# A change to a kernel

A Trainium2 kernel in raw Bass. Each change is traced through the code before it is run; then its result is given, and at the end why.

## The inputs

From the reference program:

~~~python
kernel_name = 'mk_flamingo_gated_d1_seqx_r4_ea1c3d'
~~~

The reference program's inputs, by name, type and shape:

~~~text
x: float32 [8, 256, 512]
ctx_2048: float32 [8, 256, 512]
g_xattn: float32 [1]
g_ffn: float32 [1]
L0_ffn_w1: float32 [2048, 512]
L0_ffn_b1: float32 [2048]
L0_ffn_w2: float32 [512, 2048]
L0_ffn_b2: float32 [512]
~~~

## The kernel

This version passes the check below. Parts that the changes do not touch are left out, as marked.

~~~python
from contextlib import ExitStack
import concourse.bass as bass
from concourse import mybir
F32 = mybir.dt.float32
BF16 = mybir.dt.bfloat16
F16 = mybir.dt.float16
ACT = mybir.ActivationFunctionType
ALU = mybir.AluOpType
AX = mybir.AxisListType
P = 128
B, S, D = 8, 256, 512
H, HD = 16, 32
INNER = 2048
NT = S // P
NC = D // P
NI = INNER // P
NN = INNER // 512
PAIRS = H // 2
GROUPS = H // 4
# ... lines 20 to 31 stand in the diff
EPS_RMS = 1e-6
EPS_Q = 1e-5
QMAX = 127.0
ROUND16 = 1536.0
class Batch:
    def __init__(self, n, half, parity):
        self.n, self.half, self.par = n, half, parity
def hold(eng, passed, sem, value):
    eng.wait_ge(sem, value)
    if not isinstance(value, int):
        eng.sem_inc(passed, 1)
class Chain:
    def __init__(self, eng, passed, sem):
        self.passed = passed
# ... lines 46 to 52 left out
    def hold(self):
        hold(self.eng, self.passed, self.sem, self.base + self.count)
    def link(self, ins):
        self.mark(ins)
        self.hold()
def pipeline(eng, step, chain=None):
    step(Batch(0, 0, 0), attn=True, ffn=False, prep=True)
    rounds = (B - 2) // 2
    before = chain.count if chain else 0
# ... lines 62 to 72 left out
def build(nc, x, ctxT, ctx, g_xattn, g_ffn, w1T, b1, w2T, b2, out):
    with ExitStack() as stack:
        def sb(name, shape, dt=F32):
            return stack.enter_context(nc.sbuf_tensor(name, shape, dt))
        def sem(name):
            return stack.enter_context(nc.semaphore(name))
        ident_f = sb("ident_f", [P, P])
        ident_b = sb("ident_b", [P, P], BF16)
        ident_h = sb("ident_h", [P, P], F16)
        ones_f = sb("ones_f", [P, P])
        mask = sb("mask", [P, P], BF16)
        minus_half = sb("minus_half", [P, 2])
# ... lines 85 to 90 left out
        b2_gated = sb("b2_gated", [P, D])
# ... lines 92 to 94 left out
        mag = sb("mag", [P, 2])
        w_scale = sb("w_scale", [P, 2])
        inv_w = sb("inv_w", [P, 1])
# ... lines 98 to 102 left out
        q_stack = [sb(f"q_stack{i}", [P, H, S], F16) for i in range(2)]
        exp_scale = [sb(f"exp_scale{i}", [P, 1]) for i in range(2)]
        x_mid = [sb(f"x_mid{i}", [P, NT, D]) for i in range(2)]
# ... lines 106 to 114 left out
        kh = sb("kh", [P, NC, S], F16)
        kl = sb("kl", [P, NC, S], F16)
        qh = sb("qh", [P, NC, S], F16)
        ql = sb("ql", [P, NC, S], F16)
        neg_max = sb("neg_max", [P, NT, H])
# ... lines 120 to 126 stand in the diff
        mv_y = sb("mv_y", [P, NT, 2])
        w_y = sb("w_y", [P, NT])
        gain_y = sb("gain_y", [P, NT])
        xc = sb("xc", [P, NT, D])
        amax_y = sb("amax_y", [P, NT])
        lim_y = sb("lim_y", [P, NT])
        inv_y = sb("inv_y", [P, NT])
        qs_y = sb("qs_y", [P, NT])
        dq_y = sb("dq_y", [P, NT])
        inv_dq = sb("inv_dq", [P, NT])
        rest_dq = sb("rest_dq", [P, NT])
        dq_parts = sb("dq_parts", [P, NT, 3, 3], BF16)
        dq_partsT = sb("dq_partsT", [BIAS, NT, P], BF16)
        y_int = sb("y_int", [P, NT, D], F16)
        yT = sb("yT", [P, NC, NT, P], F16)
        h = [sb(f"h{t}", [P, INNER]) for t in range(NT)]
        junk = sb("junk", [P, INNER], BF16)
        ssq = sb("ssq", [P, NT])
# ... lines 145 to 150 left out
        dq_h = sb("dq_h", [P, NT])
        h_int = [sb(f"h_int{t}", [P, INNER], F16) for t in range(NT)]
        hT = [sb(f"hT{t}", [P, NI, P], F16) for t in range(NT)]
        y_out = [sb(f"y_out{t}", [P, D]) for t in range(NT)]
# ... lines 155 to 161 stand in the diff
        dq_ps = ps_f[1][0:BIAS, 256:384].bitcast(BF16).rearrange("p (t q) -> p t q", q=P)
        o_group = ps_f[1][:, :].rearrange("p (t h e) -> p t h e", t=NT, e=2 * HD)
        consts_made = sem("consts_made")
        pick_made = sem("pick_made")
# ... lines 166 to 170 left out
        mag_added = sem("mag_added")
        mag_spread = sem("mag_spread")
        b1_split = sem("b1_split")
        b1_placed = sem("b1_placed")
        scales_made = sem("scales_made")
        b2_done = sem("b2_done")
# ... lines 177 to 188 left out
        qh_ready = sem("qh_ready")
        ql_ready = sem("ql_ready")
# ... lines 191 to 196 left out
        scores_used = sem("scores_used")
        max_split = sem("max_split")
        max_turned = sem("max_turned")
        max_ready = sem("max_ready")
        shifted_ready = sem("shifted_ready")
        exp_done = sem("exp_done")
        probs_ready = sem("probs_ready")
        pv_ready = sem("pv_ready")
        oT_ready = sem("oT_ready")
        o_ready = sem("o_ready")
        att_ready = sem("att_ready")
        mid_ready = sem("mid_ready")
        stats_y = sem("stats_y")
        gain_y_ready = sem("gain_y_ready")
        y_int_ready = sem("y_int_ready")
        lim_y_ready = sem("lim_y_ready")
        dq_split = sem("dq_split")
        bias_ready = sem("bias_ready")
        mid_gated = sem("mid_gated")
        y_turned = sem("y_turned")
        yT_ready = sem("yT_ready")
        up_ready = sem("up_ready")
        gelu_done = sem("gelu_done")
        ssq_done = sem("ssq_done")
# ... lines 221 to 226 left out
        passed = {e: sem(f"passed_{e}") for e in ("sp", "pool", "dve")}
# ... lines 228 to 237 left out
        def _(sp):
# ... lines 239 to 281 left out
            for part in range(1, 3):
                rows = slice(3 * part, 3 * part + 3)
# ... lines 284 to 294 left out
            def step(b, attn, ffn, prep):
                nxt = Batch(b.n + 1, b.half + b.par, 1 - b.par)
# ... lines 297 to 313 left out
        def _(pool):
# ... lines 315 to 330 left out
            pool.memset(ones_f[:], 1.0).then_inc(consts_made, 1)
            pool.memset(v_aug[:], 1.0).then_inc(consts_made, 1)
            order.link(pool.memset(minus_half[:], -0.5))
            def copy_v(b):
                hold(pool, passed['pool'], v_loaded, 16 * (b.n + 1))
                if isinstance(b.n, int) and b.n == 0:
                    pool.wait_ge(consts_made, 6)
                    hold(pool, passed['pool'], tanh_done, 1)
                else:
                    hold(pool, passed['pool'], pv_ready, PAIRS * b.n)
                pool.tensor_scalar(v_aug[:, :, :, 0:HD], v_in[:], tanhs[:, 0:1], 0.0,
                                   ALU.mult, ALU.add).then_inc(v_ready, 1)
            def norm1(n):
                hold(pool, passed['pool'], stats_q, n + 1)
                pool.tensor_tensor(rstd_q[:], var_q[:], minus_half[:], ALU.pow).then_inc(rstd_ready, 1)
            def reduce_k(n):
                hold(pool, passed['pool'], k_amax_ready, n + 1)
                pool.partition_all_reduce(k_top[:], k_amax[:], P,
                                          bass.bass_isa.ReduceOp.max).then_inc(k_top_ready, 1)
            def k_high(b):
                hold(pool, passed['pool'], k_scale_ready, b.n + 1)
                if not (isinstance(b.n, int) and b.n == 0):
                    hold(pool, passed['pool'], k_stacked[1 - b.par], STACKED * (b.half + b.par))
                pool.tensor_scalar(kh[:], kT[:], k_scale[:], 0.0, ALU.mult,
                                   ALU.add).then_inc(kh_ready, 1)
# ... lines 356 to 358 left out
            def rms_h(f, t):
# ... lines 360 to 366 left out
                order.link(pool.tensor_scalar(lim_h[:, at], lim_h[:, at], EPS_Q, None, ALU.max))
                order.link(pool.tensor_tensor(inv_h[:, at], lim_h[:, at], minus_one[:, 0:1], ALU.pow))
                order.link(pool.tensor_scalar(inv_h[:, at], inv_h[:, at], QMAX, 0.0, ALU.mult, ALU.add))
                order.link(pool.tensor_tensor(qs_h[:, at], gain_h[:, at], inv_h[:, at], ALU.mult))
                pool.tensor_scalar(dq_h[:, at], lim_h[:, at], w_scale[:, 1:2], 0.0, ALU.mult, ALU.add)
# ... lines 372 to 395 stand in the diff
                        diag = pT[p % 4][:, j, :].rearrange("p (s q) -> p s q", q=P)[:, 0::2, :]
                        last = pool.affine_select(out=diag, in_=diag, pattern=[[0, 2], [1, P]],
                                                  compare_op=ALU.is_ge, fill=0.0, base=0,
                                                  channel_multiplier=-1)
                    last.then_inc(probs_ready, 1)
                def add_residual(g):
                    hold(pool, passed['pool'], att_ready, GROUPS * n + g + 1)
                    if g == 0:
                        hold(pool, passed['pool'], x_loaded[b.par], 16 * (b.half + 1))
# ... lines 405 to 437 stand in the diff
        def _(act):
            act.wait_ge(small_loaded, 64)
            act.activation(tanhs[:], gates[:], ACT.Tanh).then_inc(tanh_done, 1)
            def q_high(b):
                for half in range(2):
                    act.wait_ge(q_turned, 2 * b.n + half + 1)
                    if half == 0 and not (isinstance(b.n, int) and b.n == 0):
                        act.wait_ge(q_stacked[1 - b.par], STACKED * (b.half + b.par))
                    act.activation(qh[:, 2 * half:2 * half + 2, :],
                                   ps_q[half][:],
                                   ACT.Copy).then_inc(qh_ready, 1)
            q_high(Batch(0, 0, 0))
            def step(b, attn, ffn, prep):
                n, f = b.n, b.n - 1
                def sign(piece):
                    act.wait_ge(w_loaded[piece % 2], 16 * (piece // 2 + 1))
# ... lines 454 to 504 stand in the diff
                            turn_h(t, half)
            pipeline(act, step)
# ... lines 507 to 520 stand in the diff
                        for t in range(NT):
                            last = pe.transpose(ps_q[half][:, k, t * P:(t + 1) * P],
                                                xn[:, t, c * P:(c + 1) * P], ident_f[:])
                    last.then_inc(q_turned, 1)
            def scores(b, p):
                n = b.n
# ... lines 527 to 540 stand in the diff
                    pe.matmul(s[:, P:CAUSAL], q[:, P:S], k[:, 0:S], start=False, stop=False,
                              skip_group_check=True)
                    for at in (0, S):
                        last = pe.matmul(s[:, at:at + P], ident_b[:], mask[:],
                                         start=False, stop=at == S, skip_group_check=True)
                last.then_inc(scores_ready, 1)
            def turn_max(b):
                pe.wait_ge(max_split, b.n + 1)
                for t in range(NT):
                    last = pe.transpose(maxT_ps[:, t * P:(t + 1) * P], max_hl[:, t, :], ident_h[:])
                last.then_inc(max_turned, 1)
            def shifted(b, p):
                n = b.n
                if p == 0:
# ... lines 555 to 564 stand in the diff
                last.then_inc(shifted_ready, 1)
            def times_v(b, p, prep):
                n = b.n
# ... lines 568 to 578 stand in the diff
                                         v_aug[:, k, 2 * p + j, :], pT[p % 4][:, j, keys],
                                         start=k == 0, stop=k == 1)
                last.then_inc(pv_ready, 1)
            def turn_back(b, p):
                n, g = b.n, p // 2
                pe.wait_ge(oT_ready, PAIRS * n + p + 1)
                if p % 2 == 0:
                    if g:
                        pe.wait_ge(att_ready, GROUPS * n + g)
                    elif not (isinstance(n, int) and n == 0):
# ... lines 589 to 595 stand in the diff
                pe.wait_ge(y_int_ready, NT * f + t + 1)
                if t == 0:
                    pe.wait_ge(y_done, NT * f + CREDIT)
                else:
                    pe.wait_ge(att_ready, GROUPS * (f + 1))
                    pe.wait_ge(dq_split, f + 1)
# ... lines 602 to 607 left out
                last.then_inc(y_turned, 1)
            def up(f, k):
                t, part = k // NN, k % NN
                if k == 0:
                    pe.wait_ge(yT_ready, NT * f + 1)
                elif k == 1:
                    pe.wait_ge(bias_ready, f + 1)
                else:
                    pe.wait_ge(gelu_done, NT * NN * f + k - 1)
# ... lines 617 to 620 left out
                if k == 0:
                    pe.wait_ge(bias_ready, f + 1)
                pe.matmul(ps_f[k % 2][:, :], dq_partsT[:, t, :], b1_parts[:, cols],
                          start=False, stop=True).then_inc(up_ready, 1)
            def turn_h(f, t, half):
                if half:
                    pe.wait_ge(hT_ready, 2 * (NT * f + t) + 1)
                else:
                    pe.wait_ge(h_int_ready, NT * f + t + 1)
                    if t == 0:
                        pe.wait_ge(gelu_done, NT * NN * (f + 1))
# ... lines 632 to 638 left out
            def down(f, t, chunks=range(NI)):
                if chunks[0] == 0:
                    pe.wait_ge(hT_ready, 2 * (NT * f + t) + 2)
                for i in chunks:
                    last = pe.matmul(ps_f[0][:, :], hT[t][:, i, :], w2_sign[:, i, :],
                                     start=i == 0, stop=i == NI - 1)
                if chunks[-1] == NI - 1:
                    last.then_inc(down_ready, 1)
# ... lines 647 to 706 stand in the diff
            order = Chain(dve, passed['dve'], dve_order)
            order.per_round = 2 * DVE_LINKS
            def stats1(n, half, par):
# ... lines 710 to 714 left out
            def stats1_sum(n):
# ... lines 716 to 719 left out
                dve.tensor_scalar(var_q[:], mv_q[:, :, 1], EPS_LN, None, ALU.add).then_inc(stats_q, 1)
            def norm1(n, par):
                dve.wait_ge(rstd_ready, n + 1)
                if not (isinstance(n, int) and n == 0):
                    dve.wait_ge(q_turned, 2 * n)
                for t in range(NT):
                    last = dve.tensor_scalar(xn[:, t, :], x_in[par][:, t, :], mv_q[:, t, 0:1],
                                             rstd_q[:, t:t + 1], ALU.subtract, ALU.mult)
                last.then_inc(xn_ready, 1)
            def q_low(b):
                for half in range(2):
                    dve.wait_ge(qh_ready, 2 * b.n + half + 1)
# ... lines 732 to 734 left out
                    dve.tensor_tensor(ql[:, two, :], ps_q[half][:],
                                      qh[:, two, :], ALU.subtract).then_inc(ql_ready, 1)
# ... lines 737 to 750 left out
            def k_scales(par):
# ... lines 752 to 755 left out
                dve.tensor_scalar(k_scale[:], k_scale[:], K_TOP, None,
                                  ALU.mult).then_inc(k_scale_ready, 1)
            def k_low(b):
# ... lines 759 to 761 left out
                dve.scalar_tensor_tensor(out=kl[:], in0=kT[:], scalar=k_scale[:], in1=kh[:],
                                         op0=ALU.mult, op1=ALU.subtract).then_inc(kl_ready, 1)
            def row_max(n, p):
# ... lines 765 to 776 stand in the diff
                order.mark(dve.tensor_copy(max_hl[:, :, 0:H], neg_max[:]))
                order.wait()
                dve.tensor_tensor(max_hl[:, :, H:2 * H], neg_max[:], max_hl[:, :, 0:H],
                                  ALU.subtract).then_inc(max_split, 1)
            def spread_max(n, par):
                dve.wait_ge(max_turned, n + 1)
                order.mark(dve.tensor_copy(maxT[PARTS * HD:P, :], maxT_ps))
                order.wait()
                for heads in (slice(0, 4), slice(4, H)):
                    dve.tensor_copy(q_stack[par][PARTS * HD:P, heads, :],
                                    maxT[PARTS * HD:P, None, :].to_broadcast((
                                        2 * H, heads.stop - heads.start, S))).then_inc(max_ready, 1)
            def scale_att(n, g):
                dve.wait_ge(o_ready, GROUPS * n + g + 1)
                order.mark(dve.reciprocal(inv_sum[:], o_group[:, :, :, HD]))
                order.wait()
                if not (isinstance(n, int) and n == 0):
                    dve.wait_ge(mid_ready, GROUPS * (n - 1) + g + 1)
                dve.tensor_tensor(
                    att[:, :, g * P:(g + 1) * P].rearrange("p t (h e) -> p t h e", e=HD),
                    o_group[:, :, :, 0:HD], inv_sum[:, :, :, None].to_broadcast((P, NT, 4, HD)),
                    ALU.mult).then_inc(att_ready, 1)
            def y_sums(n, par):
                dve.wait_ge(mid_ready, GROUPS * (n + 1))
                for t in range(NT):
                    order.mark(dve.bn_stats(bn_y[:, t, :], x_mid[par][:, t, :]))
            def y_stats():
                order.hold()
                for t in range(NT):
                    order.mark(dve.bn_aggr(mv_y[:, t, :], bn_y[:, t, :]))
            def y_centre(par):
                order.wait()
                dve.tensor_scalar(w_y[:], mv_y[:, :, 1], D * (1 + EPS_RMS), D * EPS_RMS * EPS_LN,
                                  ALU.mult, ALU.add).then_inc(stats_y, 1)
# ... lines 811 to 816 left out
            def y_limit(n):
                dve.wait_ge(gain_y_ready, n + 1)
# ... lines 819 to 825 left out
                dve.sem_inc(lim_y_ready, 1)
            def y_round(n):
# ... lines 828 to 832 left out
                if not (isinstance(n, int) and n == 0):
                    dve.wait_ge(y_turned, NT * n)
                for t in range(NT):
                    dve.tensor_scalar(y_int[:, t, :], xc[:, t, :], qs_y[:, t:t + 1], ROUND16,
                                      ALU.mult, ALU.add).then_inc(y_int_ready, 1)
            def largest_h(f, t):
                dve.wait_ge(gelu_done, NN * (NT * f + t + 1))
                dve.tensor_reduce(amax_h[:, t:t + 1], h[t][:], AX.X, ALU.max,
                                  apply_absolute_value=True).then_inc(amax_h_ready, 1)
            def finish(f, par, t):
                dve.wait_ge(down_ready, NT * f + t + 1)
                dve.wait_ge(mid_gated, f + 1)
                dve.wait_ge(out_stored[t], 16 * (f + CREDIT))
                dve.scalar_tensor_tensor(out=y_out[t][:], in0=ps_f[0][:, :], scalar=dq_h[:, t:t + 1],
                                         in1=x_mid[par][:, t, :], op0=ALU.mult,
                                         op1=ALU.add).then_inc(y_done, 1)
            def weights(pieces):
                for piece in pieces:
                    dve.wait_ge(w_loaded[piece % 2], 16 * (piece // 2 + 1))
                    dve.tensor_reduce(mag_part[:, piece // 4, piece % 4:piece % 4 + 1],
                                      h[piece % 2][:], AX.X, ALU.add,
                                      apply_absolute_value=True).then_inc(w_summed, 1)
            def add_weights():
                dve.wait_ge(w_summed, 8)
                dve.tensor_reduce(mag[:], mag_part[:], AX.X, ALU.add).then_inc(mag_added, 1)
                dve.tensor_scalar(b2_gated[:], b2_row[:], tanhs[:, 1:2], None,
                                  ALU.mult).then_inc(b2_done, 1)
            def weight_scales():
                dve.wait_ge(mag_spread, 1)
# ... lines 862 to 867 left out
                dve.tensor_scalar(w_scale[:, 1:2], w_scale[:, 1:2], tanhs[:, 1:2], None,
                                  ALU.mult).then_inc(scales_made, 1)
            def split_b1():
# ... lines 871 to 876 left out
                dve.tensor_tensor(b1_part[1], b1_rest[:], b1_part[0], ALU.subtract).then_inc(b1_split, 1)
# ... lines 878 to 881 left out
            norm1(0, 0)
            k_exponent(0)
            k_scales(0)
            q_low(Batch(0, 0, 0))
# ... lines 886 to 893 stand in the diff
                nxt = Batch(n + 1, b.half + b.par, other)
# ... lines 895 to 960 stand in the diff
def kernel(x, ctx_2048, g_xattn, g_ffn, L0_ffn_w1, L0_ffn_b1, L0_ffn_w2, L0_ffn_b2):
    import numpy as np
    import concourse.bacc as bacc
# ... lines 964 to 983 left out
~~~

## The check

Each version is built for the chip and then run in the instruction-level simulator with its race detector on. The run must end, and the outputs must be finite and agree with the reference within bounds. A version can fail by a data race, a semaphore race, a deadlock, NaN or inf, wrong values, a read of memory that it has not written, or a refusal by the build. The simulator fills memory that was never written with NaN and refuses most reads of bytes that still belong to an earlier tile. The race detector takes semaphore waits and drains, with what follows from them, as order. Queue order serves between TensorE's matmuls and transposes, except in the row-tile case below; on another engine it does not order a compute instruction's write after an earlier compute instruction's read, whatever the distance. It also counts as data races, when nothing orders them, two engines on one PSUM bank and 32-partition quadrant, reads included; two matmuls from different row tiles of one tiling mode into one bank and quadrant; and two Pool instructions in which different Q7 cores both read or both write the same 16 partitions, the cores being counted from each operand's start partition. A wait on an engine's compute instruction covers its earlier compute instructions. Most reads of SBUF or PSUM bytes last written under another tensor's name are refused, padding included.

## Change 1, to the kernel above

~~~diff
--- before.py
+++ after.py
@@ -20,12 +20,10 @@
 CAUSAL = P + S
 SCALE = float(HD) ** -0.5
 PARTS = 3
-EARLY = 4
 STACKED = 16 * 4 * PARTS
 K_TOP = 16.0
 TINY = 1e-30
 MASKED = -1.0e30
-TURN_H = {1: (0, 0), 2: (0, 1), 5: (1, 0), 6: (1, 1)}
 BIAS = 9
 CREDIT = 1
 EPS_LN = 1e-5
@@ -120,7 +118,7 @@
         max_hl = sb("max_hl", [P, NT, 2 * H], F16)
         maxT = sb("maxT", [P, S], F16)
         pT = [sb(f"pT{i}", [P, 2, CAUSAL]) for i in range(4)]
-        oT = [sb(f"oT{i}", [P, S]) for i in range(2)]
+        oT = [sb(f"oT{i}", [P, S]) for i in range(4)]
         inv_sum = sb("inv_sum", [P, NT, 4])
         att = sb("att", [P, NT, D])
         bn_y = sb("bn_y", [P, NT, 6])
@@ -155,7 +153,7 @@
         ps_s = [stack.enter_context(nc.psum_tensor(f"ps_s{i}", [P, 2, 512], F32)) for i in range(2)]
         ps_q = [stack.enter_context(nc.psum_tensor(f"ps_q{i}", [P, 2, S], F32)) for i in range(2)]
         ps_f = [stack.enter_context(nc.psum_tensor(f"ps_f{i}", [P, 512], F32)) for i in range(2)]
-        maxT_ps = ps_s[0][0:2 * H, 0, CAUSAL:512].bitcast(F16)
+        maxT_ps = ps_s[1][0:2 * H, 0, CAUSAL:512].bitcast(F16)
         mag_ps = ps_f[0][:, 0:2]
         b1_part = [h_int[i][0:BIAS].bitcast(BF16) for i in range(2)]
         ps_o = ps_f[1][:, :].rearrange("p (t e) -> p t e", t=NT)
@@ -372,24 +370,32 @@
             def round_h(f, t):
                 pool.tensor_scalar(h_int[t][:], h[t][:], qs_h[:, t:t + 1], ROUND16,
                                    ALU.mult, ALU.add).then_inc(h_int_ready, 1)
+            def scale_y(n):
+                hold(pool, passed['pool'], stats_y, n + 1)
+                pool.tensor_tensor(gain_y[:], w_y[:], minus_half[:], ALU.pow).then_inc(gain_y_ready, 1)
+                hold(pool, passed['pool'], lim_y_ready, n + 1)
+                if isinstance(n, int) and n == 0:
+                    pool.wait_ge(scales_made, 1)
+                order.link(pool.tensor_scalar(inv_dq[:], inv_y[:], inv_w[:], 0.0, ALU.mult, ALU.add))
+                def thrice(v):
+                    return v[:, :, None].to_broadcast((P, NT, 3))
+                order.link(pool.tensor_scalar(dq_parts[:, :, :, 0], thrice(inv_dq), 1.0, 0.0,
+                                              ALU.mult, ALU.add))
+                order.link(pool.tensor_tensor(rest_dq[:], inv_dq[:], dq_parts[:, :, 0, 0], ALU.subtract))
+                order.link(pool.tensor_scalar(dq_parts[:, :, :, 1], thrice(rest_dq), 1.0, 0.0,
+                                              ALU.mult, ALU.add))
+                pool.tensor_tensor(dq_parts[:, :, :, 2], thrice(rest_dq), dq_parts[:, :, :, 1],
+                                   ALU.subtract).then_inc(dq_split, 1)
+            def add_b2(f, par):
+                if isinstance(f, int) and f == 0:
+                    pool.wait_ge(b2_done, 1)
+                hold(pool, passed['pool'], y_int_ready, NT * (f + 1))
+                pool.tensor_tensor(x_mid[par][:], x_mid[par][:],
+                                   b2_gated[:, None, :].to_broadcast((P, NT, D)),
+                                   ALU.add).then_inc(mid_gated, 1)
             def step(b, attn, ffn, prep):
                 n, f = b.n, b.n - 1
                 nxt = Batch(n + 1, b.half + b.par, 1 - b.par)
-                if attn:
-                    copy_v(b)
-                if prep:
-                    reduce_k(n + 1)
-                    norm1(n + 1)
-                if prep:
-                    k_high(nxt)
-                if ffn:
-                    rms_h(f, 0)
-                    round_h(f, 0)
-                if ffn and not attn:
-                    rms_h(f, 1)
-                    round_h(f, 1)
-                if not attn:
-                    return
                 def mask_probs(p):
                     hold(pool, passed['pool'], exp_done, PAIRS * n + p + 1)
                     for j in range(2):
@@ -405,33 +411,32 @@
                     cols = slice(g * P, (g + 1) * P)
                     pool.tensor_tensor(x_mid[b.par][:, :, cols], x_in[b.par][:, :, cols],
                                        att[:, :, cols], ALU.add).then_inc(mid_ready, 1)
-                for p in range(PAIRS):
-                    mask_probs(p)
-                    if ffn and p == 1:
-                        rms_h(f, 1)
-                        round_h(f, 1)
-                    if p >= 3 and p % 2:
-                        add_residual((p - 3) // 2)
-                add_residual(GROUPS - 1)
-                hold(pool, passed['pool'], stats_y, n + 1)
-                pool.tensor_tensor(gain_y[:], w_y[:], minus_half[:], ALU.pow).then_inc(gain_y_ready, 1)
-                hold(pool, passed['pool'], lim_y_ready, n + 1)
-                order.link(pool.tensor_scalar(inv_dq[:], inv_y[:], inv_w[:], 0.0, ALU.mult, ALU.add))
-                def thrice(v):
-                    return v[:, :, None].to_broadcast((P, NT, 3))
-                order.link(pool.tensor_scalar(dq_parts[:, :, :, 0], thrice(inv_dq), 1.0, 0.0,
-                                              ALU.mult, ALU.add))
-                order.link(pool.tensor_tensor(rest_dq[:], inv_dq[:], dq_parts[:, :, 0, 0], ALU.subtract))
-                order.link(pool.tensor_scalar(dq_parts[:, :, :, 1], thrice(rest_dq), 1.0, 0.0,
-                                              ALU.mult, ALU.add))
-                pool.tensor_tensor(dq_parts[:, :, :, 2], thrice(rest_dq), dq_parts[:, :, :, 1],
-                                   ALU.subtract).then_inc(dq_split, 1)
-                if isinstance(n, int) and n == 0:
-                    hold(pool, passed['pool'], b2_done, 1)
-                hold(pool, passed['pool'], y_int_ready, NT * (n + 1))
-                pool.tensor_tensor(x_mid[b.par][:], x_mid[b.par][:],
-                                   b2_gated[:, None, :].to_broadcast((P, NT, D)),
-                                   ALU.add).then_inc(mid_gated, 1)
+                def round_tile(t):
+                    rms_h(f, t)
+                    round_h(f, t)
+                if attn:
+                    copy_v(b)
+                    for p in range(4):
+                        mask_probs(p)
+                if ffn:
+                    add_b2(f, 1 - b.par)
+                if prep:
+                    reduce_k(n + 1)
+                    norm1(n + 1)
+                    k_high(nxt)
+                if ffn:
+                    round_tile(0)
+                    round_tile(1)
+                if attn:
+                    mask_probs(4)
+                    add_residual(0)
+                    mask_probs(5)
+                    add_residual(1)
+                    mask_probs(6)
+                    mask_probs(7)
+                    add_residual(2)
+                    add_residual(3)
+                    scale_y(n)
             order.per_round = 2 * POOL_LINKS
             pipeline(pool, step, order)
         @block.scalar
@@ -454,51 +459,87 @@
                     dst = w1_sign[:, piece, :] if piece < 4 else \
                         w2_sign[:, 4 * (piece - 4):4 * (piece - 3), :].rearrange("p i n -> p (i n)")
                     act.activation(dst, h[piece % 2][:], ACT.Sign).then_inc(w_signed, 1)
-                if ffn:
-                    for t in range(NT):
-                        act.wait_ge(y_turned, NT * f + t + 1)
-                        act.activation(yT[:, :, t, :], ps_f[t][:, 0:256].bitcast(F16)
-                                       .rearrange("p (c q) -> p c q", q=P), ACT.Copy,
-                                       bias=-ROUND16).then_inc(yT_ready, 1)
-                    act.activation(dq_partsT[:], dq_ps, ACT.Copy).then_inc(bias_ready, 1)
-                    for t in range(NT):
-                        for part in range(NN):
-                            act.wait_ge(up_ready, NN * (NT * f + t) + part + 1)
-                            act.activation(h[t][:, part * 512:(part + 1) * 512],
-                                           ps_f[part % 2][:, :], ACT.Gelu,
-                                           scale=dq_y[:, t:t + 1]).then_inc(gelu_done, 1)
-                        act.wait_ge(gelu_done, NN * (NT * f + t + 1))
-                        act.activation(junk[:], h[t][:], ACT.Square,
-                                       accum_out=ssq[:, t:t + 1]).then_inc(ssq_done, 1)
-                if prep:
-                    q_high(Batch(n + 1, b.half + b.par, 1 - b.par))
+                def turn_y(t):
+                    act.wait_ge(y_turned, NT * f + t + 1)
+                    act.activation(yT[:, :, t, :], ps_f[t][:, 0:256].bitcast(F16)
+                                   .rearrange("p (c q) -> p c q", q=P), ACT.Copy,
+                                   bias=-ROUND16).then_inc(yT_ready, 1)
+                def gelu(k):
+                    t, part = k // NN, k % NN
+                    act.wait_ge(up_ready, NT * NN * f + k + 1)
+                    act.activation(h[t][:, part * 512:(part + 1) * 512], ps_f[k % 2][:, :], ACT.Gelu,
+                                   scale=dq_y[:, t:t + 1]).then_inc(gelu_done, 1)
+                def square(t):
+                    act.wait_ge(gelu_done, NN * (NT * f + t + 1))
+                    act.activation(junk[:], h[t][:], ACT.Square,
+                                   accum_out=ssq[:, t:t + 1]).then_inc(ssq_done, 1)
+                def exp(p):
+                    act.wait_ge(shifted_ready, PAIRS * n + p + 1)
+                    if p >= 4:
+                        act.wait_ge(pv_ready, PAIRS * n + p - 3)
+                    elif not (isinstance(n, int) and n == 0):
+                        act.wait_ge(pv_ready, PAIRS * (n - 1) + p + 5)
+                    act.activation(pT[p % 4][:], ps_s[0][:, :, 0:CAUSAL], ACT.Exp,
+                                   scale=exp_scale[b.par][:]).then_inc(exp_done, 1)
                 def keep_oT(p):
                     act.wait_ge(pv_ready, PAIRS * n + p + 1)
-                    if p >= 2:
-                        act.wait_ge(o_ready, GROUPS * n + (p - 2) // 2 + 1)
-                    act.activation(oT[p % 2][:], ps_q[p % 2][:, 0, :], ACT.Copy).then_inc(oT_ready, 1)
+                    if p >= 4:
+                        act.wait_ge(o_ready, GROUPS * n + (p - 4) // 2 + 1)
+                    elif not (isinstance(n, int) and n == 0):
+                        act.wait_ge(o_ready, GROUPS * (n - 1) + p // 2 + 3)
+                    act.activation(oT[p % 4][:], ps_q[p % 2][:, 0, :], ACT.Copy).then_inc(oT_ready, 1)
                 def turn_h(t, half):
                     act.wait_ge(h_turned, 2 * (NT * f + t) + half + 1)
                     act.activation(hT[t][:, 8 * half:8 * half + 8, :],
                                    ps_f[0][:, :].bitcast(F16).rearrange("p (i q) -> p i q", q=P),
                                    ACT.Copy, bias=-ROUND16).then_inc(hT_ready, 1)
                 if attn:
-                    for p in range(PAIRS):
-                        if p >= 3:
-                            keep_oT(p - 3)
-                        act.wait_ge(shifted_ready, PAIRS * n + p + 1)
-                        if p >= 4:
-                            act.wait_ge(pv_ready, PAIRS * n + p - 3)
-                        elif not (isinstance(n, int) and n == 0):
-                            act.wait_ge(pv_ready, PAIRS * (n - 1) + p + 5)
-                        act.activation(pT[p % 4][:], ps_s[p % 2][:, :, 0:CAUSAL], ACT.Exp,
-                                       scale=exp_scale[b.par][:]).then_inc(exp_done, 1)
-                        if not ffn:
-                            sign(p)
-                        elif p in TURN_H:
-                            turn_h(*TURN_H[p])
-                    for p in range(PAIRS - 3, PAIRS):
-                        keep_oT(p)
+                    exp(0)
+                    exp(1)
+                    keep_oT(0)
+                    exp(2)
+                    keep_oT(1)
+                    exp(3)
+                    keep_oT(2)
+                if ffn:
+                    for t in range(NT):
+                        turn_y(t)
+                    act.activation(dq_partsT[:], dq_ps, ACT.Copy).then_inc(bias_ready, 1)
+                if not ffn:
+                    sign(0)
+                    sign(1)
+                if attn:
+                    keep_oT(3)
+                if ffn:
+                    for k in range(4):
+                        gelu(k)
+                    square(0)
+                    gelu(4)
+                if prep:
+                    q_high(Batch(n + 1, b.half + b.par, 1 - b.par))
+                if ffn:
+                    for k in range(5, 8):
+                        gelu(k)
+                    square(1)
+                if attn:
+                    exp(4)
+                    if ffn:
+                        turn_h(0, 0)
+                        turn_h(0, 1)
+                    exp(5)
+                    keep_oT(4)
+                    exp(6)
+                    keep_oT(5)
+                    if ffn:
+                        turn_h(1, 0)
+                    exp(7)
+                    keep_oT(6)
+                    if ffn:
+                        turn_h(1, 1)
+                    keep_oT(7)
+                    if not ffn:
+                        for piece in range(2, 8):
+                            sign(piece)
                 else:
                     for t in range(NT):
                         for half in range(2):
@@ -507,14 +548,10 @@
         @block.tensor
         def _(pe):
             pe.wait_ge(consts_made, 6)
-            def turn_q(b, ffn):
+            def turn_q(b):
                 pe.wait_ge(xn_ready, b.n + 1)
                 if not (isinstance(b.n, int) and b.n == 0):
-                    if ffn:
-                        pe.wait_ge(oT_ready, PAIRS * (b.n - 1))
-                    else:
-                        pe.wait_ge(ql_ready, 2 * b.n)
-                        pe.wait_ge(qh_ready, 2 * b.n)
+                    pe.wait_ge(oT_ready, PAIRS * (b.n - 1) + 4)
                 for half in range(2):
                     for k in range(2):
                         c = 2 * half + k
@@ -527,14 +564,13 @@
                 if p == 0:
                     pe.wait_ge(k_stacked[b.par], STACKED * (b.half + 1))
                     pe.wait_ge(q_stacked[b.par], STACKED * (b.half + 1))
-                if p < 2:
-                    if not (isinstance(n, int) and n == 0):
-                        pe.wait_ge(exp_done, PAIRS * (n - 1) + p + 7)
-                else:
-                    pe.wait_ge(scores_used, PAIRS * n + p - 1)
+                if p:
+                    pe.wait_ge(scores_used, PAIRS * n + p)
+                elif not (isinstance(n, int) and n == 0):
+                    pe.wait_ge(max_ready, 2 * n - 1)
                 rows = slice(0, PARTS * HD)
                 for j in range(2):
-                    s, q, k = ps_s[p % 2][:, j, :], q_stack[b.par][rows, 2 * p + j], \
+                    s, q, k = ps_s[1][:, j, :], q_stack[b.par][rows, 2 * p + j], \
                         k_stack[b.par][rows, 2 * p + j]
                     pe.matmul(s[:, 0:P], q[:, 0:P], k[:, 0:P], start=True, stop=False,
                               skip_group_check=True)
@@ -555,10 +591,10 @@
                     pe.wait_ge(max_ready, 2 * n + 1)
                 elif p == 2:
                     pe.wait_ge(max_ready, 2 * n + 2)
-                if p >= 2:
-                    pe.wait_ge(exp_done, PAIRS * n + p - 1)
+                if p or not (isinstance(n, int) and n == 0):
+                    pe.wait_ge(exp_done, PAIRS * n + p)
                 for j in range(2):
-                    s, q, k = ps_s[p % 2][:, j, :], q_stack[b.par][:, 2 * p + j], \
+                    s, q, k = ps_s[0][:, j, :], q_stack[b.par][:, 2 * p + j], \
                         k_stack[b.par][:, 2 * p + j]
                     pe.matmul(s[:, 0:S], k[:, 0:P], q[:, 0:S], start=True, stop=True)
                     last = pe.matmul(s[:, S:CAUSAL], k[:, P:S], q[:, P:S], start=True, stop=True)
@@ -568,11 +604,14 @@
                 pe.wait_ge(probs_ready, PAIRS * n + p + 1)
                 if p == 0:
                     pe.wait_ge(v_ready, n + 1)
-                if p >= 2:
+                if p in (4, 5) and prep:
+                    pe.wait_ge(ql_ready, 2 * (n + 1) + p - 3)
+                    pe.wait_ge(qh_ready, 2 * (n + 1) + p - 3)
+                elif p >= 2 or not (isinstance(n, int) and n == 0):
                     pe.wait_ge(oT_ready, PAIRS * n + p - 1)
-                elif prep:
-                    pe.wait_ge(ql_ready, 2 * (n + 1) + p + 1)
-                    pe.wait_ge(qh_ready, 2 * (n + 1) + p + 1)
+                else:
+                    pe.wait_ge(ql_ready, p + 1)
+                    pe.wait_ge(qh_ready, p + 1)
                 for k, keys, queries in ((0, slice(0, S), slice(0, S)), (1, slice(S, CAUSAL), slice(P, S))):
                     for j in range(2):
                         last = pe.matmul(ps_q[p % 2][2 * HD * j:2 * HD * (j + 1), 0, queries],
@@ -589,7 +628,7 @@
                         pe.wait_ge(gelu_done, NT * NN * n)
                 for t in range(NT):
                     last = pe.transpose(ps_o[:, t, (p % 2) * P:(p % 2) * P + P],
-                                        oT[p % 2][:, t * P:(t + 1) * P], ident_f[:])
+                                        oT[p % 4][:, t * P:(t + 1) * P], ident_f[:])
                 if p % 2:
                     last.then_inc(o_ready, 1)
             def turn_y(f, t):
@@ -647,60 +686,97 @@
             def step(b, attn, ffn, prep):
                 n, f = b.n, b.n - 1
                 nxt = Batch(n + 1, b.half + b.par, 1 - b.par)
+                if attn:
+                    shifted(b, 0)
+                    shifted(b, 1)
+                    times_v(b, 0, prep)
+                    shifted(b, 2)
+                    times_v(b, 1, prep)
+                    shifted(b, 3)
+                    times_v(b, 2, prep)
+                    shifted(b, 4)
                 if ffn:
                     for t in range(NT):
                         turn_y(f, t)
-                for k in range(8):
-                    if attn and k + EARLY < PAIRS:
-                        scores(b, k + EARLY)
-                    if ffn:
+                    up(f, 0)
+                if attn:
+                    times_v(b, 3, prep)
+                if ffn:
+                    for k in range(1, 5):
                         up(f, k)
-                    if prep and k == 4:
-                        turn_q(nxt, ffn)
+                if prep:
+                    turn_q(nxt)
+                if ffn:
+                    for k in range(5, 8):
+                        up(f, k)
                 if attn:
-                    turn_max(b)
-                    for p in range(PAIRS):
-                        shifted(b, p)
-                        if p >= 2:
-                            times_v(b, p - 2, prep)
-                        if p >= 3:
-                            turn_back(b, p - 3)
-                        if ffn and p in TURN_H:
-                            turn_h(f, *TURN_H[p])
-                        if ffn and p == 3:
-                            down(f, 0)
-                    times_v(b, PAIRS - 2, prep)
-                    turn_back(b, PAIRS - 3)
+                    turn_back(b, 0)
+                    turn_back(b, 1)
+                    if ffn:
+                        turn_h(f, 0, 0)
+                    times_v(b, 4, prep)
+                    if ffn:
+                        turn_h(f, 0, 1)
+                    shifted(b, 5)
                     if prep:
                         scores(nxt, 0)
-                    times_v(b, PAIRS - 1, prep)
-                    turn_back(b, PAIRS - 2)
+                    turn_back(b, 2)
+                    turn_back(b, 3)
                     if prep:
                         scores(nxt, 1)
-                    if ffn:
-                        down(f, 1, range(4))
-                    turn_back(b, PAIRS - 1)
-                    if ffn:
-                        down(f, 1, range(4, NI))
-                    if not ffn:
-                        pe.wait_ge(mag_added, 1)
-                        pe.matmul(mag_ps, ones_f[:], mag[:], start=True,
-                                  stop=True).then_inc(mag_spread, 1)
-                        pe.wait_ge(scales_made, 1)
-                    if prep:
-                        for p in range(2, EARLY):
-                            scores(nxt, p)
+                    times_v(b, 5, prep)
+                    shifted(b, 6)
+                    if ffn:
+                        down(f, 0, range(8))
+                    if prep:
+                        scores(nxt, 2)
+                    if ffn:
+                        down(f, 0, range(8, NI))
+                    turn_back(b, 4)
+                    times_v(b, 6, prep)
+                    shifted(b, 7)
+                    if prep:
+                        scores(nxt, 3)
+                    turn_back(b, 5)
+                    if ffn:
+                        turn_h(f, 1, 0)
+                    times_v(b, 7, prep)
+                    if ffn:
+                        turn_h(f, 1, 1)
+                    turn_back(b, 6)
+                    if prep:
+                        scores(nxt, 4)
+                    turn_back(b, 7)
+                    if prep:
+                        scores(nxt, 5)
+                    if ffn:
+                        down(f, 1, range(5))
+                    if prep:
+                        scores(nxt, 6)
+                    if ffn:
+                        down(f, 1, range(5, 10))
+                    if prep:
+                        scores(nxt, 7)
+                    if ffn:
+                        down(f, 1, range(10, NI))
+                    if prep:
+                        turn_max(nxt)
                 else:
                     for t in range(NT):
                         for half in range(2):
                             turn_h(f, t, half)
                         down(f, t)
                 if not ffn:
+                    pe.wait_ge(mag_added, 1)
+                    pe.matmul(mag_ps, ones_f[:], mag[:], start=True,
+                              stop=True).then_inc(mag_spread, 1)
+                    pe.wait_ge(scales_made, 1)
                     pe.wait_ge(w_signed, 8)
                     pe.wait_ge(b1_placed, 32)
-            turn_q(Batch(0, 0, 0), False)
-            for p in range(EARLY):
+            turn_q(Batch(0, 0, 0))
+            for p in range(PAIRS):
                 scores(Batch(0, 0, 0), p)
+            turn_max(Batch(0, 0, 0))
             pipeline(pe, step)
         @block.vector
         def _(dve):
@@ -765,12 +841,12 @@
                 dve.wait_ge(scores_ready, PAIRS * n + p + 1)
                 if p == 0 and not (isinstance(n, int) and n == 0):
                     dve.wait_ge(max_split, n)
-                s = ps_s[p % 2]
+                s = ps_s[1]
                 for t, cols in ((0, slice(0, P)), (1, slice(P, CAUSAL))):
                     last = dve.tensor_reduce(neg_max[:, t, 2 * p:2 * p + 2], s[:, :, cols], AX.X,
                                              ALU.max, negate=True)
                 last.then_inc(scores_used, 1)
-            def split_max(n, par):
+            def split_max(n):
                 dve.wait_ge(scores_used, PAIRS * (n + 1))
                 if not (isinstance(n, int) and n == 0):
                     dve.wait_ge(max_turned, n)
@@ -886,8 +962,10 @@
             k_low(Batch(0, 0, 0))
             dve.wait_ge(tanh_done, 1)
             split_b1()
-            for p in range(EARLY):
+            for p in range(PAIRS):
                 row_max(0, p)
+            split_max(0)
+            spread_max(0, 0)
             def step(b, attn, ffn, prep):
                 n, f = b.n, b.n - 1
                 other = 1 - b.par
@@ -895,66 +973,57 @@
                 if prep:
                     k_largest(n + 1)
                     stats1(n + 1, nxt.half, other)
-                if attn:
-                    row_max(n, 4)
-                if prep:
                     stats1_sum(n + 1)
-                if attn:
-                    row_max(n, 5)
-                if prep:
                     k_exponent(n + 1)
-                if attn:
-                    row_max(n, 6)
-                if prep:
                     norm1(n + 1, other)
                     k_scales(other)
-                if attn:
-                    row_max(n, 7)
-                    split_max(n, b.par)
+                if not ffn:
+                    weights((0, 1))
+                if ffn:
+                    largest_h(f, 0)
                 if prep:
                     k_low(nxt)
-                if attn:
-                    spread_max(n, b.par)
-                if prep:
                     q_low(nxt)
-                if not ffn:
-                    weights((0, 1))
-                if ffn:
-                    largest_h(f, 0)
+                if ffn:
                     largest_h(f, 1)
                 if attn:
                     scale_att(n, 0)
-                    if not ffn:
-                        weights((2, 3))
+                    if prep:
+                        row_max(n + 1, 0)
+                    scale_att(n, 1)
+                    if prep:
+                        row_max(n + 1, 1)
+                        row_max(n + 1, 2)
                 if ffn:
                     finish(f, other, 0)
                 if attn:
-                    scale_att(n, 1)
+                    if prep:
+                        row_max(n + 1, 3)
+                    scale_att(n, 2)
+                    if prep:
+                        row_max(n + 1, 4)
+                    scale_att(n, 3)
+                    if prep:
+                        row_max(n + 1, 5)
+                    y_sums(n, b.par)
+                    if prep:
+                        row_max(n + 1, 6)
+                    y_stats()
+                    y_centre(b.par)
+                    if prep:
+                        row_max(n + 1, 7)
+                        split_max(n + 1)
+                    y_limit(n)
                     if not ffn:
-                        weights((4, 5))
-                    scale_att(n, 2)
-                    if prep:
-                        row_max(n + 1, 0)
-                    scale_att(n, 3)
-                    if not ffn:
-                        weights((6, 7))
+                        spread_max(n + 1, other)
+                        weights(range(2, 8))
                         add_weights()
                         weight_scales()
-                    if prep:
-                        row_max(n + 1, 1)
-                    y_sums(n, b.par)
-                    if ffn:
-                        finish(f, other, 1)
-                    y_stats()
-                    if prep:
-                        row_max(n + 1, 2)
-                    y_centre(b.par)
-                    if prep:
-                        row_max(n + 1, 3)
-                    y_limit(n)
                     y_round(n)
-                elif ffn:
+                if ffn:
                     finish(f, other, 1)
+                if prep and ffn:
+                    spread_max(n + 1, other)
             pipeline(dve, step, order)
 DVE_LINKS = 25
 POOL_LINKS = 18
~~~

### Trace

1. The diff, hunk by hunk.
 - Constants: EARLY and TURN_H go.
 - `oT` grows from 2 to 4 slots, 1 KiB per partition each.
 - `maxT_ps` moves from `ps_s[0]` to `ps_s[1]`, f32 columns 384:512, partitions 0:32.
 - Pool: `scale_y` and `add_b2` are split out. `add_b2` runs one step later, and the order becomes masks 0-3, add_b2, prep, rounds, masks 4-7 with residuals 0 and 1 among them, residuals 2 and 3, scale_y.
 - ACT: exp always reads `ps_s[0]`; keep_oT uses `oT[p % 4]`; gelu comes between exp 3 and exp 4.
 - PE: scores always go to `ps_s[1]` and shifted to `ps_s[0]`; there are new waits in turn_q and times_v; scores and turn_max of the next batch run inside the step.
 - DVE: all row_max, split_max and spread_max for n+1 run in step n; weights 2-7 follow spread_max.

2. `ps_s[1]` under scores. For p>0 the wait is `scores_used, PAIRS*n+p`. At n=1, p=1 that is 9, the count after row_max(1,0), so pair 0 has been read. At n=1, p=0 the wait is `max_ready` 1, which follows the DVE copy out of `maxT_ps` for batch 0, marked and waited before the two increments. turn_max(1) waits `max_split` 2; split_max(1) first waited `scores_used` 16. PE and DVE never meet in that bank.

3. `ps_s[0]` under shifted. The wait is `exp_done, PAIRS*n+p`: n=0, p=1 gives 1, n=3, p=0 gives 24, n=7, p=7 gives 63. Each is the exp immediately before. ACT's reads and PE's writes are ordered.

4. `ps_q` has three users. times_v(n,0) for n>0 waits `oT_ready` 8n-1, the copy of pair 6 of the batch before, same bank. For n=0 it waits `ql_ready` 1 and `qh_ready` 1. turn_q(n+1) waits `oT_ready` 8n+4, so pairs 0-3 are copied. times_v 4 and 5 wait `ql_ready` and `qh_ready` 2(n+1)+1 and +2, the two halves. In step 7, where prep is false, they fall to `oT_ready` 59 and 60, pairs 2 and 3. Ordered throughout.

5. Do the four `oT` slots close? keep_oT(4) waits `o_ready` 4n+1, after turn_back 0 and 1. keep_oT(0) at n=1 waits `o_ready` 3, covering pairs 4 and 5 of batch 0. keep_oT(2) waits 4, pairs 6 and 7. All slots are free at their reuse.

6. `ps_f[1]` holds up outputs, `dq_ps` and `o_group`. turn_y(f,1) waits `att_ready` 4(f+1). turn_back(b,0) waits `gelu_done` 8n, all gelus of f. Later groups wait `att_ready` 4n+g. `ps_f[0]` is entered by turn_y under `y_done` 2f+1; the gate of turn_h(1,0) after finish 0 is among left-out lines that do not change.

7. Deadlock in a steady step, first half. PE reaches shifted 4 on exp 3, turn_y on the previous step's y_round and dq_split, up(0) on `bias_ready`. ACT produces bias before keep_oT(3), so times_v 3 follows. Pool after mask 3 needs `y_int_ready` 2(f+1), from DVE's previous step, then k_amax, stats and k_scale, which DVE issues first. DVE's k_exponent waits on reduce_k, its norm1 on Pool's norm1, and k_high waits on k_scales: no circle. q_low waits on q_high, placed after gelu 4; turn_q is after up(4). largest_h(1) needs gelu 7; up(5) needs gelu 3. It flows.

8. Second half. Rounds of both tiles precede mask 4, and turn_h(0,0) precedes times_v 4; neither needs pair 4. ACT: exp 4, turn_h twice, exp 5, keep 4. scores(nxt,1) needs row_max 0, after scale_att 0, after turn_back 1. scores(nxt,2) needs row_max 1, after scale_att 1, after turn_back 3. scores 4 needs row_max 3, behind finish 0, after down(0), issued earlier. scores 6 needs row_max 5, behind scale_att 3, after turn_back 7. scores 7 needs row_max 6, behind y_sums, which needs residual 3 only. turn_max follows. No cycle.

9. `q_stack` and the shared scratch. spread_max(n+1) overwrites rows 96:128 last read by shifted(n-1,7). It waits `max_turned` n+2, a PE transpose issued later; the Trainium skill's TensorE page states that matmuls complete in program order, so the reads are over. `maxT` itself: PE's shifted(n,2) waited `max_ready` 2n+2 before turn_max(n+1), covering the earlier copies.

10. `add_b2` moved across steps. Its `b2_done` wait applies only when f is an int 0, and in a loop it may vanish. `y_int_ready` 2 comes from y_round(0), which follows `b2_gated` on DVE, and a wait on a compute instruction covers earlier compute instructions. The sum into `x_mid` also lies after all y reads, and finish waits `mid_gated`. `inv_w` in scale_y(0) has gained `scales_made`.

11. DVE in step 0: y_limit(0) now precedes weight_scales. Does it read `w_scale`? Lines 819 to 825 are left out; the printed ones do not show such a read, and y_round stays after weight_scales.

12. Step 0 weights. ACT signs pieces 2-7 after keep 7, and DVE sums them after spread_max(1), which needs scores of batch 1 and so its stacking DMAs. Would SP hold those DMAs behind weight loads? Pieces 2 and 3 can be freed early; pieces 4-7 cannot. Where SP issues them is left out. If stacking comes after pieces 0 and 1 and before pieces 4-7 nothing blocks: PE reaches turn_max(1) before waiting `mag_added`, and Pool waits `scales_made` only after gain_y.

13. Chains. Split and spread marks move by one step, so a steady DVE step keeps 25 and Pool keeps 18. The drain step has add_b2, rounds, turn_h, down and both finishes. `chunks[-1]` works on ranges, and `split_max` lost its argument at every call. SBUF grows by 2 KiB; the total cannot be formed.

14. Weighing. Every printed bank and slot reuse closes. The riskiest new access is PE's scores(n+1,0) into the bank of `maxT_ps`, closed by `pe.wait_ge(max_ready, 2 * n - 1)`. The residual danger is a hang in step 0 through SP's unseen order, then an early `w_scale` read in y_limit. The forecast is a pass.

Verdict before the run: it passes the check (chance of passing: 66 in 100).

### Result

The version passed the check.

## Why change 1 passed

A near version read memory that it had not written, or went out of bounds:

~~~text
RuntimeError: Attempt to read data for sbuf tensor inv_w (id: 24) accessed memory that's uninitialized
~~~

From that version to this one:

~~~diff
--- before.py
+++ after.py
@@ -375,4 +375,6 @@
                 pool.tensor_tensor(gain_y[:], w_y[:], minus_half[:], ALU.pow).then_inc(gain_y_ready, 1)
                 hold(pool, passed['pool'], lim_y_ready, n + 1)
+                if isinstance(n, int) and n == 0:
+                    pool.wait_ge(scales_made, 1)
                 order.link(pool.tensor_scalar(inv_dq[:], inv_y[:], inv_w[:], 0.0, ALU.mult, ALU.add))
                 def thrice(v):
~~~

The weakest place is the first use of `inv_w`. The old DVE order in step 0 ran `weight_scales()` and later `y_limit(n)`, so Pool's wait on `lim_y_ready` also covered the weight constants. The change issues `y_limit(n)` first, then `spread_max(n + 1, other)`, `weights(range(2, 8))`, `add_weights()` and `weight_scales()`. `lim_y_ready` therefore reaches 1 while `inv_w` may still be unwritten.

What keeps it right in `scale_y` is `pool.wait_ge(scales_made, 1)`, placed before `order.link(pool.tensor_scalar(inv_dq[:], inv_y[:], inv_w[:], ...))`. `scales_made` is raised by the last instruction of `weight_scales`. By the check's rule, a wait on an engine's compute instruction covers its earlier compute instructions. The write of `inv_w` is not printed; it is likely among the left-out lines of `weight_scales`.

The near version differs by that wait and its `if` alone. Its message, "sbuf tensor inv_w (id: 24) accessed memory that's uninitialized", names the operand of that Pool read. The wait makes no cycle: PE issues all of step 0's attention work, `scores(nxt, 7)` and `turn_max(nxt)` before the `mag_spread` matmul, and none of it needs `scale_y`. DVE's `y_limit(0)`, ahead of `weight_scales()`, does wait on `gain_y_ready`, but Pool issues the instruction that raises it before the new wait. Only n = 0 needs the wait, since the constants stay valid afterwards.

On a chip. No chip run of this version is shown, and a pass in the simulator leaves that open.

The trace in hindsight. The trace reached the pass mostly through steps 2 to 9, whose semaphore counts recount correctly. The real risk gets one clause in step 10, "has gained `scales_made`". The trace never says that moving `y_limit(n)` ahead of `weight_scales()` made that wait necessary, and step 14 names the `maxT_ps` bank as the riskiest access instead. Step 11 noticed the reorder but tested only `w_scale`, on left-out lines; step 12 rested on SP's unseen order, step 6 on the unseen gate of `turn_h`, and step 13's 25 and 18 on unseen links. The pass settles for the simulator that step 0 does not hang and that `y_limit(0)` reads nothing unwritten.

To carry over. When a producer's signal is moved ahead of other work on its engine, list what every waiter on that signal reads afterwards, one-time constants such as `inv_w` included, and find the wait that now covers each.
